# A change to a kernel

A Trainium2 kernel in raw Bass. Each change is traced through the code before it is run; then its result is given, and at the end why.

## The inputs

From the reference program:

~~~python
kernel_name = 'mk_lm_tower_d1_tok_ids256_r4_2f75c2'
~~~

The reference program's inputs, by name, type and shape:

~~~text
x: int32 [2, 1024]
L0_tok_emb_byte: float32 [64, 64]
L0_tok_hash_tables: float32 [4, 1024, 64]
L0_tok_Wq: float32 [64, 64]
L0_tok_bq: float32 [64]
L0_tok_conv_w: float32 [64, 1, 4]
L0_tok_conv_b: float32 [64]
L0_tok_Win: float32 [132, 128]
L0_tok_b_in: float32 [128]
L0_tok_Wg: float32 [128, 32]
L0_tok_bg: float32 [32]
L0_tok_Wi: float32 [128, 32]
L0_tok_bi: float32 [32]
L0_tok_Wo: float32 [32, 128]
L0_tok_bo: float32 [128]
L0_tok_ln_g: float32 [128]
L0_tok_ln_b: float32 [128]
L0_tok_mlp_w: float32 [3, 128, 128]
L0_tok_mlp_b: float32 [3, 128]
L0_tok_Wout: float32 [128, 64]
L0_tok_bout: float32 [64]
L0_attn_ln_gamma: float32 [64]
L0_attn_ln_beta: float32 [64]
L0_attn_Wq: float32 [64, 64]
L0_attn_bq: float32 [64]
L0_attn_Wk: float32 [64, 64]
L0_attn_bk: float32 [64]
L0_attn_Wv: float32 [64, 64]
L0_attn_bv: float32 [64]
L0_attn_Wpos: float32 [64, 64]
L0_attn_bpos: float32 [64]
L0_attn_Wo: float32 [64, 64]
L0_attn_bo: float32 [64]
L0_attn_u_bias: float32 [1, 4, 1, 16]
L0_attn_v_bias: float32 [1, 4, 1, 16]
L0_ffn_Wr: float32 [64, 8]
L0_ffn_br: float32 [8]
L0_ffn_W1: float32 [8, 64, 64]
L0_ffn_b1: float32 [8, 64]
L0_ffn_g1: float32 [8, 64]
L0_ffn_be1: float32 [8, 64]
L0_ffn_m1: float32 [8, 64]
L0_ffn_v1: float32 [8, 64]
L0_ffn_W2: float32 [8, 64, 64]
L0_ffn_b2: float32 [8, 64]
L0_ffn_g2: float32 [8, 64]
L0_ffn_be2: float32 [8, 64]
L0_ffn_m2: float32 [8, 64]
L0_ffn_v2: float32 [8, 64]
L0_ffn_Wo: float32 [8, 64, 64]
L0_ffn_bo: float32 [8, 64]
~~~

## The kernel

This version passes the check below. Parts that the changes do not touch are left out, as marked.

~~~python
from contextlib import ExitStack
import numpy as np
import concourse.bass as bass
from concourse import mybir
F32 = mybir.dt.float32
BF16 = mybir.dt.bfloat16
I32 = mybir.dt.int32
U32 = mybir.dt.uint32
ALU = mybir.AluOpType
ACT = mybir.ActivationFunctionType
AX = mybir.AxisListType
P = 128
B, T = 2, 1024
NT = T // P
NC = 2
CT = T // NC
TC = CT // P
V = 64
E = 64
H = 128
SS = 32
NW = 4
# ... lines 23 to 25 left out
KC = 4
SCH = 32
NQ = 4
QT = T // NQ
QG = QT // SCH
NL = 3
NH, HD = 4, 16
REL = 30
NR = 2 * REL + 1
HALF = 64
LPAD = HALF + 1
PW = 192
WIN = 192
EDGE = 32
NP6 = 96
NE, NPAIR = 8, 4
# ... lines 42 to 45 left out
QKG = ((0, 0), (0, 1), (1, 0), (0, 2), (2, 0), (1, 1))
UNITS = B * NC
STEPS = 16
# ... lines 49 to 57 stand in the diff
    ("weigh", UNITS - 1, 6), ("route", 0, 1), ("weigh", UNITS - 1, 7), ("kept", UNITS - 1), ("route", 0, 2),
    ("finish", UNITS - 1, 0), ("route", 0, 3), ("finish", UNITS - 1, 1), ("pair", 0), ("finish", UNITS - 1, 2), ("pair", 1),
    ("finish", UNITS - 1, 3), ("finish", UNITS - 1, 4), ("norm", 1, 0), ("pair", 2), ("norm", 1, 1), ("pair", 3),
    ("pair", 4), ("norm", 1, 2), ("pair", 5), ("route", 1, 1), ("pair", 6), ("route", 1, 2), ("route", 1, 3),
    *(("pair", g) for g in range(7, 2 * B * NPAIR)))
def order():
    steps = list(PROLOGUE)
    for t in range(STEPS * (UNITS + 1) + LAG):
# ... lines 66 to 77 left out
                steps.append(("finish", u, (4, 5, 8, 10, 11).index(k)))
        u = (t + 1 - LAG) // STEPS - 1
        if t == STEPS * (u + 1) + LAG - 1 and 0 <= u < UNITS:
# ... lines 81 to 88 stand in the diff
    power = [1]
    for _ in range(max(WINDOWS) - 1):
        power.append(power[-1] * BASE % MOD)
    band = np.zeros((P, 2, NW, P), np.float32)
    for k, w in enumerate(WINDOWS):
# ... lines 94 to 119 left out
def spans(pack):
    at, out = 0, {}
# ... lines 122 to 129 left out
def tower(nc, a):
    with ExitStack() as ctx:
        def sb(name, shape, dt=F32):
            return ctx.enter_context(nc.sbuf_tensor(name, shape, dt))
        made = {}
        def sem(name):
            if name not in made:
                made[name] = ctx.enter_context(nc.semaphore(name))
            return made[name]
        ps = ctx.enter_context(nc.psum_tensor("ps", [P, 8, 512], F32))
        bank = [ps[:, i, :] for i in range(8)]
        w128, w64, cols, rows = sb("w128", [P, N128]), sb("w64", [P, N64]), sb("cols", [P, NCOL]), sb("rows", [P, NROW])
        ident, band = sb("ident", [P, P]), sb("band", [P, 2, NW, P])
# ... lines 143 to 161 left out
        hT = sb("hT", [H, B * T])
        scan = sb("scan", [P, 6, QT])
        th, ga, gd, d0, d1, cum = (scan[:, i, :] for i in range(6))
# ... lines 165 to 167 left out
        endsf = sb("endsf", [SS, NQ, 2, QG])
        carry = sb("carry", [SS, 1 + NQ * QG])
        carryq = sb("carryq", [P, QG])
        bnc, bns = sb("bnc", [P, NC, TC, 6]), sb("bns", [P, NC, TC, 2])
        rs, rt, rv = sb("rs", [P, 32]), sb("rt", [P, 32]), sb("rv", [P, 32])
        xn = sb("xn", [P, NC, TC, H])
        act_s = sb("act_s", [H, NC, CT])
        qsc, qbi, vbi, bgh = sb("qsc", [P, 1]), sb("qbi", [P, 1]), sb("vbi", [E, 1]), sb("bgh", [P, 1])
        htok = sb("htok", [P, B * NT, E])
# ... lines 177 to 180 left out
        lnT = sb("lnT", [P, B * T])[:]
        qk32 = act_s[:].rearrange("p c t -> p (c t)")
        hfTf = hfT[:].rearrange("p b t -> p (b t)")
        qv, wT = hfTf[:, 0:T], hfTf[:, T:2 * T]
# ... lines 185 to 187 left out
        qst, kst = sb("qst", [P, B, NH, T], BF16), sb("kst", [P, B, NH, T], BF16)
        vt = sb("vt", [P, B, NT, NH, 32])
        pad = probf.rearrange("p (c n h w) -> p c n h w", c=NC, n=TC, h=NH)
        bias = sb("bias", [P, B, NT, NH, WIN])
        pend = sb("pend", [P, B, NT, NH, 2])
        mx = sb("mx", [P, B, NT, NH, 3])
# ... lines 194 to 205 left out
        bo8 = sb("bo8", [NE, E])
        rwm = sb("rwm", [P, TC])
        ff = bias[:, 0].rearrange("p n h w -> p (n h w)").rearrange("p (s t) -> p s t", t=CT)
        f1, f2, f3 = ff[:, 0:2], ff[:, 2:4], ff[:, 4:4 + NPAIR]
        wbc = (ff[:, 4 + NPAIR:4 + 2 * NPAIR], sb("wbc1", [P, NPAIR, CT])[:])
        spare = bias[:, 1].rearrange("p n h w -> p (n h w)").bitcast(I32)
        xrep, xsh = spare[0:V + NW, 0:B * T], spare[0:V + NW, B * T:2 * B * T]
        def c128(name):
            return w128[:, S128[name][0]:S128[name][1]]
        def c64(name, n=E):
            return w64[0:n, S64[name][0]:S64[name][1]]
        def col(name, i=0, n=P):
            return cols[0:n, SCOL[name][0] + i:SCOL[name][0] + i + 1]
# ... lines 219 to 223 left out
        def padding(c, at, to, of):
            rows_ = pad[:, c].rearrange("p n h w -> p (n h) w")
            return rows_[:, :, at:to], rows_[:, :, of:of + 1].to_broadcast([P, TC * NH, to - at])
        skew = a["skew"]
        block = ctx.enter_context(nc.Block())
        @block.sync
        def _(sp):
            def load(name, dst, src):
                sp.dma_start(dst, src).then_inc(sem(name), 16)
# ... lines 233 to 238 left out
            sp.wait_ge(sem("xsh_set"), 1)
# ... lines 240 to 246 left out
            load("ld_w", rows[:], a["rows"].to_broadcast([P, NROW]))
            load("ld_w", w128[:], a["w128"])
            load("ld_f", pair[:].rearrange("e a p -> e (a p)"), a["pair"])
            load("ld_f", bo8[:], a["bo8"])
            for b in range(B):
                for i in range(3):
# ... lines 253 to 265 stand in the diff
                    sp.wait_ge(sem("padded"), 2 * (i + 1))
# ... lines 267 to 284 stand in the diff
            for i, u in enumerate(EXPERT_UNITS):
                sp.wait_ge(sem("fin"), i + 1)
                sp.dma_start(a["out"][u // NC, (u % NC) * CT:(u % NC + 1) * CT, :].rearrange("(n p) e -> p n e", p=P),
                             fin[:, u * TC:(u + 1) * TC, :]).then_inc(sem("stored"), 16)
            sp.wait_ge(sem("stored"), 16 * 2 * B)
        @block.gpsimd
        def _(pool):
# ... lines 292 to 310 left out
            pool.wait_ge(sem("states"), NQ * B)
            nc.gpsimd.memset(w2bd, 0.0).then_inc(sem("w2_zero"), 1)
        @block.scalar
        def _(act):
            def af(out, in_, func, done, **kw):
                nc.scalar.activation(out, in_, func, **kw).then_inc(sem(done), 1)
            act.wait_ge(sem("ld_w"), 16 * 4)
            def windows(b, c):
                i = b * NC + c
                act.wait_ge(sem("sc_shift"), i + 1)
                af(sc[:].rearrange("p n k -> p (n k)"), sc[:].rearrange("p n k -> p (n k)"), ACT.Exp, "sc_exp",
                   scale=E ** -0.5)
            def hidden(b, c):
# ... lines 324 to 327 left out
                for half in range(2):
                    at = KC - 1 - half + c * CT
# ... lines 330 to 333 left out
                af(cf[:], bank[1][0:E, :], ACT.Silu, "cf", bias=col("conv_b", 0, E))
                act.wait_ge(sem("pe_h0"), i + 1)
                af(hT[:, i * CT:(i + 1) * CT], bank[3], ACT.Silu, "h0", bias=col("b_in"))
            def tail(b, k):
                if k == 0:
# ... lines 339 to 350 stand in the diff
                    if b and not l:
                        act.wait_ge(sem("parts"), 3 * b)
                    for c in range(NC):
                        i = (b * NL + l) * NC + c
# ... lines 355 to 391 stand in the diff
                        act.wait_ge(sem(f"skew_out{c}"), 16 * B)
                for e in (2 * (STEPS * u + j), 2 * (STEPS * u + j) + 1):
# ... lines 394 to 396 left out
                    af(prob[:, e % RING, :], bank[4 + e % 2], ACT.Exp, "exp")
# ... lines 398 to 419 left out
            def route(c, k):
# ... lines 421 to 426 left out
                elif k == 3:
                    for p in range(NPAIR):
                        act.wait_ge(sem("pe_wbc"), c * NPAIR + p + 1)
# ... lines 430 to 436 left out
            def pair_step(g):
# ... lines 438 to 444 left out
                if g >= 2:
                    act.wait_ge(sem("f3"), g - 1)
# ... lines 447 to 453 left out
        def _(dve):
            n_chain = [0]
            v = nc.vector
            def link(ins):
                n_chain[0] += 1
                ins.then_inc(sem("dve_chain"), 1)
                dve.wait_ge(sem("dve_chain"), n_chain[0])
# ... lines 461 to 487 left out
            v.tensor_copy(gtab[0:V, :], bank[2][0:V, 0:H]).then_inc(sem("tab"), 1)
            v.tensor_tensor(qtab[:], bank[2][0:V, H:H + E], row("bq")[0:V, :], ALU.add).then_inc(sem("tab"), 1)
# ... lines 490 to 494 left out
            for h in range(NH):
                v.tensor_scalar(posb[0:E, h, :], bank[2][0:E, 256:256 + NR], col("bpos", 0, E),
                                c64("heads")[:, h:h + 1], ALU.add, ALU.mult).then_inc(sem("tab"), 1)
            v.memset(posb[E:P], 0.0).then_inc(sem("tab"), 1)
            v.tensor_copy(identb[:], ident[:]).then_inc(sem("tab"), 1)
            v.tensor_scalar(nstart[:], c128("start"), -1.0, 1.0, ALU.mult, ALU.add).then_inc(sem("tab"), 1)
            v.tensor_scalar(bgh[:], col("bg"), 0.5, None, ALU.mult).then_inc(sem("tab"), 1)
            v.memset(qsc[0:E, :], 0.25).then_inc(sem("tab"), 1)
            v.memset(qsc[E:P, :], 1.0).then_inc(sem("tab"), 1)
            link(v.tensor_tensor(qbi[:], col("bqk"), col("u"), ALU.add))
            v.tensor_tensor(vbi[:], col("bqk", 0, E), col("v", 0, E), ALU.add).then_inc(sem("tabx"), 1)
            dve.wait_ge(sem("tabx"), 1)
            v.tensor_scalar(qbi[0:E, :], qbi[0:E, :], 0.25, None, ALU.mult).then_inc(sem("tab"), 1)
            v.tensor_scalar(vbi[:], vbi[:], 0.25, None, ALU.mult).then_inc(sem("tab"), 1)
# ... lines 509 to 518 left out
            def windows(b, c):
# ... lines 520 to 539 left out
                v.tensor_reduce(hf[:], prod[:].rearrange("p n k e -> p n e k"), AX.X, ALU.add).then_inc(sem("hf"), 1)
            def tail(b, k):
                if k == 0:
                    dve.wait_ge(sem("pe_gd"), b + 1)
                    hb = hT[:, b * T:(b + 1) * T]
# ... lines 545 to 551 stand in the diff
                    link(v.tensor_tensor(d0, ga, nstart[:], ALU.mult))
                    link(v.tensor_tensor_scan(cum, d0, d1, 0.0, ALU.mult, ALU.add))
                    link(v.tensor_scalar(d0, cum, 1e-8, None, ALU.max))
                    link(v.reciprocal(d0, d0))
                    link(v.tensor_tensor(d0, gd, d0, ALU.mult))
                    link(v.tensor_tensor_scan(cw[:], nstart[:], d0, 0.0, ALU.mult, ALU.add))
                    link(v.tensor_tensor(aw[:], cum, cw[:], ALU.mult))
                    v.tensor_copy(ends[:, 0, :], cum[:, SCH - 1::SCH])
                    v.tensor_copy(ends[:, 1, :], aw[:, SCH - 1::SCH]).then_inc(sem("ends"), 1)
                elif k == 1:
# ... lines 562 to 575 stand in the diff
                    if b:
                        dve.wait_ge(sem("pe_y"), NC * b)
                    for q in range(NQ):
                        r = slice(SS * q, SS * q + SS)
# ... lines 580 to 586 stand in the diff
                            last = v.bn_stats(bnc[:, c, n, :], y[c][:, n, :])
                    link(last)
# ... lines 589 to 596 left out
                    for c in range(NC):
                        for n in range(TC):
                            v.tensor_scalar(xn[:, c, n, :], y[c][:, n, :], bns[:, c, n, 0:1],
                                            rs[:, c * TC + n:c * TC + n + 1], ALU.subtract, ALU.mult
                                            ).then_inc(sem("xn"), 1)
                elif 5 <= k < 5 + NL:
                    for c in range(NC):
                        i = (b * NL + k - 5) * NC + c
                        h = hT[:, (b * NC + c) * CT:(b * NC + c + 1) * CT]
                        dve.wait_ge(sem("mlp_silu"), i + 1)
                        dve.wait_ge(sem("pe_mlp"), i + 1)
                        v.tensor_tensor(h, h, act_s[:, c, :], ALU.add).then_inc(sem("mlp_add"), 1)
                elif k == 5 + NL:
                    dve.wait_ge(sem("pe_out"), b + 1)
                    v.tensor_tensor(htok[:, b * NT:(b + 1) * NT, :], bank[4].rearrange("p (n e) -> p n e", n=NT),
                                    row("bout", NT), ALU.add).then_inc(sem("htok"), 1)
            over = lambda x: x.rearrange("p (b n o) -> p b n o", b=2, o=1).to_broadcast([P, 2, TC, E])
            la4, lc2 = la.rearrange("p (b n) e -> p b n e", b=2), lc[:].rearrange("p (b n) -> p b n", b=2)
            def center(i, h):
                if i:
                    dve.wait_ge(sem("pe_lnT"), NC * i)
                link(v.tensor_reduce(lc2, h, AX.X, ALU.add))
                link(v.tensor_scalar(lc[:], lc[:], 1.0 / E, None, ALU.mult))
                v.tensor_tensor(la4, h, over(lc[:]), ALU.subtract).then_inc(sem("centered"), 1)
            def scale(i, twice):
# ... lines 622 to 624 left out
                if twice:
                    link(v.tensor_scalar(rv[:, 0:NT], lc[:], (1.0 + EPS_LN) / E, EPS_LN + EPS_LN ** 2, ALU.mult, ALU.add))
                else:
                    link(v.tensor_scalar(rv[:, 0:NT], lc[:], 1.0 / E, EPS_LN, ALU.mult, ALU.add))
                rsqrt(rv[:, 0:NT], NT)
                v.tensor_tensor(la4, la4, over(rs[:, 0:NT]), ALU.mult).then_inc(sem("ln"), 1)
            def setup(b, k):
# ... lines 632 to 639 stand in the diff
                    v.tensor_copy(part[0][:], qk32).then_inc(sem("parts"), 1)
                    dve.wait_ge(sem("parts"), 3 * b + 1)
                    link(v.tensor_tensor(qk32, qk32, part[0][:], ALU.subtract))
                    v.tensor_copy(part[1][:], qk32).then_inc(sem("parts"), 1)
                    dve.wait_ge(sem("parts"), 3 * b + 2)
# ... lines 645 to 668 stand in the diff
                    v.tensor_reduce(mx[:, b, n, h, 2:3], s1024[:, hi:T], AX.X, ALU.max)
                o = lo - (t0 - EDGE)
                if i >= 2:
                    dve.wait_ge(sem("mx"), i - 1)
                v.tensor_tensor_reduce(out=junk[:, i % 2, 0:hi - lo], in0=s1024[:, lo:hi],
                                       in1=bias[:, b, n, h, o:o + hi - lo], scale=1.0, scalar=-3.0e38,
                                       op0=ALU.add, op1=ALU.max, accum_out=mx[:, b, n, h, 1:2]).then_inc(sem("mx"), 1)
                if j == STEPS - 1:
                    max_rows(u)
            def max_rows(u):
                b, c = divmod(u, NC)
                ns = slice(c * TC, (c + 1) * TC)
                far, m3 = pend[:, b, ns], mx[:, b, ns]
                dve.wait_ge(sem("mx"), 16 * (u + 1))
# ... lines 683 to 695 left out
            def normalize(u):
# ... lines 697 to 699 left out
                for n in range(TC):
                    v.tensor_tensor(ctxn[:, n].rearrange("p (h d) -> p h d", h=NH), t4[:, n, :, 0:HD],
                                    den[:, n].rearrange("p (h o) -> p h o", o=1).to_broadcast([P, NH, HD]),
                                    ALU.mult).then_inc(sem("ctxn"), 1)
            def residual(u):
# ... lines 705 to 707 left out
                v.tensor_tensor(h, h, bank[6][:, 0:TC * E].rearrange("p (n e) -> p n e", n=TC), ALU.add
                                ).then_inc(sem("htok"), 1)
# ... lines 710 to 714 left out
            def norm_step(c, k):
                if k == 0:
                    dve.wait_ge(sem("htok"), B + (B - 1) * NC + c + 1)
# ... lines 718 to 720 left out
            def route(c, k):
                if k == 1:
# ... lines 723 to 731 left out
                    link(v.tensor_reduce(rwm[:], rw, AX.X, ALU.add))
                    link(v.reciprocal(rwm[:], rwm[:]))
# ... lines 734 to 740 stand in the diff
            def pair_step(g):
# ... lines 742 to 750 stand in the diff
                     "norm": norm_step, "route": route, "pair": pair_step}
            for what, *at in order():
                if what in steps:
                    steps[what](*at)
        @block.tensor
        def _(pe):
            mm = nc.tensor.matmul
            def tr_(out, in_, n=P):
                return nc.tensor.transpose(out, in_, ident[0:n, 0:n])
            pe.wait_ge(sem("ld_ident"), 16)
            pe.wait_ge(sem("xf"), 1)
            tr_(bank[0][:, 0:B * NT], xf[:], B * NT).then_inc(sem("pe_x"), 1)
# ... lines 763 to 772 left out
            mm(bank[2][0:E, 256:256 + NR], c64("wpos"), c64("encT"), start=True, stop=True).then_inc(sem("pe_tab"), 1)
            pe.wait_ge(sem("tab"), 18)
            pe.wait_ge(sem("onehot"), 2)
            def windows(b, c):
                i = b * NC + c
                for q in ((0, 1) if i == 0 else (i + 1,) if i + 1 < B * NC else ()):
                    if q >= 2:
                        pe.wait_ge(sem("sc_shift"), q - 1)
                    for n in range(TC):
                        t0 = (q * TC + n) * P
                        last = mm(bank[q % 2 * 2][:, n * E:(n + 1) * E], onehot[0:V, t0:t0 + P], qtab[:], start=True, stop=True)
                    last.then_inc(sem("pe_q"), 1)
            def hidden(b, c):
# ... lines 786 to 801 left out
                mm(bank[3], c64("winh"), cf[:], start=False, stop=True).then_inc(sem("pe_h0"), 1)
            def tail(b, k):
                if k == 0:
                    pe.wait_ge(sem("h0"), NC * (b + 1))
                    if b:
# ... lines 807 to 825 stand in the diff
                    pe.wait_ge(sem("h_bo"), b + 1)
                    pe.wait_ge(sem("states"), NQ * (b + 1))
# ... lines 828 to 834 stand in the diff
                elif k == 4:
                    for c in range(NC):
# ... lines 837 to 858 stand in the diff
                    for n in range(NT):
                        last = mm(bank[4][:, n * E:(n + 1) * E], hT[:, b * T + n * P:b * T + (n + 1) * P], c128("wout"),
                                  start=True, stop=True)
                    last.then_inc(sem("pe_out"), 1)
            def ln_transposes(i, first):
                pe.wait_ge(sem("ln"), i + 1)
                for c in range(2):
                    for n in range(TC):
# ... lines 867 to 897 stand in the diff
                h, n = j % NH, c * TC + j // NH
                i = STEPS * u + j
# ... lines 900 to 911 stand in the diff
                b, c = divmod(u, NC)
                k, h = divmod(i, NH)
# ... lines 914 to 921 stand in the diff
                t0 = c * CT
                left, right = min(max(k * P, t0), t0 + CT), min(max((k + 1) * P, t0), t0 + CT)
                def product(rows_, s0, s1, q0, q1, at, stop):
                    return mm(o[at:at + s1 - s0, q0 - t0:q1 - t0], kst[0:rows_, b, h, s0:s1], qst[0:rows_, b, h, q0:q1],
# ... lines 926 to 946 left out
            def weigh(u, k):
# ... lines 948 to 951 left out
                for h in range(NH):
                    last = mm(bank[7][32 * h:32 * h + 32, :], vt[:, b, k, h, :], prob[:, ((u * NT + k) * NH + h) % RING, :],
                              start=(k == 0), stop=(k == NT - 1))
                last.then_inc(sem("pe_pv"), 1)
            def exps(u, j):
# ... lines 957 to 966 stand in the diff
                for h in range(NH):
                    for n in range(TC):
                        last = mm(bank[6][32 * h:32 * h + 9, n * P:(n + 1) * P],
# ... lines 970 to 994 left out
                        pe.wait_ge(sem("mx"), UNITS * STEPS)
                    ln_transposes(B + c, 4 * c)
            def route(c, k):
                if k == 1:
                    pe.wait_ge(sem("lnT"), 2 * (B + c + 1))
                    if c:
                        pe.wait_ge(sem("htok"), B + UNITS)
                    for n in range(TC):
                        o, t0 = bank[4 * c + 2][:, n * NE:(n + 1) * NE], c * CT + n * P
# ... lines 1004 to 1011 left out
                elif k == 3:
                    pe.wait_ge(sem("wT"), c + 1)
                    pe.wait_ge(sem("ld_f"), 16 * 4)
                    for p in range(NPAIR):
                        if p >= 2:
                            pe.wait_ge(sem("wbc"), NPAIR * c + p - 1)
                        mm(bank[4 * c + p % 2], pair[:, p, :], wT[:, c * CT:(c + 1) * CT], start=True, stop=True
                           ).then_inc(sem("pe_wbc"), 1)
            def first_layer(g):
                u, p = EXPERT_UNITS[g // NPAIR], g % NPAIR
                if g >= 2:
# ... lines 1023 to 1039 stand in the diff
                if g == 0:
                    pe.wait_ge(sem("wbc"), NPAIR)
                    first_layer(g)
                if g + 1 < UNITS * NPAIR:
                    first_layer(g + 1)
                pe.wait_ge(sem("f1"), g + 1)
# ... lines 1046 to 1055 stand in the diff
            for what, *at in order():
                if what in steps:
                    steps[what](*at)
def skewed(skew, b, ns, g):
    flat = skew[b, ns].rearrange("n h p c -> (n h) (p c)")
    at = HALF * g * PW + LPAD - 2
    return flat[:, at:at + HALF * (PW - 1)].rearrange("m (i c) -> i m c", c=PW - 1)[:, :, 0:2 * HALF]
def layout(inputs):
# ... lines 1064 to 1092 left out
    side = lambda pack, d: np.concatenate([d[n] for n, _ in pack], 1)
# ... lines 1094 to 1100 left out
def kernel(**inputs):
# ... lines 1102 to 1105 left out
    tensors = {k: nc.dram_tensor("in_" + k, v.shape, mybir.dt.from_np(v.dtype), kind="ExternalInput").ap()
               for k, v in arrays.items()}
    tensors["out"] = nc.dram_tensor("result", (B, T, E), F32, kind="ExternalOutput").ap()
    tensors["skew"] = nc.dram_tensor("skewed", (B, NT, NH, P, PW), F32).ap()
    tensors["parts"] = nc.dram_tensor("query_key_parts", (B, 3, 2, NH, HD, T), BF16).ap()
    tower(nc, tensors)
    return run_bass_kernel_spmd(nc, [{"in_" + k: v for k, v in arrays.items()}], core_ids=[0]).results[0]["result"]
~~~

## The check

Each version is built for the chip and then run in the instruction-level simulator with its race detector on. The run must end, and the outputs must be finite and agree with the reference within bounds. A version can fail by a data race, a semaphore race, a deadlock, NaN or inf, wrong values, a read of memory that it has not written, or a refusal by the build. The simulator fills memory that was never written with NaN and refuses most reads of bytes that still belong to an earlier tile.

## Change 1, to the kernel above

~~~diff
--- before.py
+++ after.py
@@ -49,9 +49,10 @@
 PROLOGUE = (
     ("windows", 0, 0), ("hidden", 0, 0), ("windows", 0, 1), ("hidden", 0, 1), ("tail", 0, 0), ("tail", 0, 1),
     ("tail", 0, 2), ("windows", 1, 0), ("tail", 0, 3), ("hidden", 1, 0), ("windows", 1, 1), ("tail", 0, 4), ("tail", 0, 5),
-    ("tail", 0, 6), ("hidden", 1, 1), ("tail", 0, 7), ("tail", 0, 8), ("tail", 1, 0), ("setup", 0, 0), ("tail", 1, 1),
-    ("setup", 0, 1), ("tail", 1, 2), ("setup", 0, 2), ("setup", 0, 3), *(("tail", 1, k) for k in range(3, 9)))
-BESIDE = {1 + 2 * k: (("setup", 1, k),) for k in range(4)} | {
+    ("tail", 0, 6), ("hidden", 1, 1), ("tail", 0, 7), ("tail", 0, 8), ("setup", 0, 0), ("setup", 0, 1), ("tail", 1, 0),
+    ("setup", 0, 2), ("setup", 0, 3), ("setup", 0, 4), ("tail", 1, 1), ("setup", 0, 5), ("setup", 0, 6), ("tail", 1, 2),
+    ("tail", 1, 3), ("tail", 1, 4))
+BESIDE = {k: (("tail", 1, 5 + k),) for k in range(4)} | {4 + k: (("setup", 1, k),) for k in range(7)} | {
     STEPS * UNITS + LAG + 12: (("norm", 0, 0),), STEPS * UNITS + LAG + 13: (("norm", 0, 1),),
     STEPS * UNITS + LAG + 15: (("norm", 0, 2),)}
 EPILOGUE = (
@@ -81,8 +82,10 @@
             steps.append(("rows", u))
         steps += BESIDE.get(t, ())
     return (*steps, *EPILOGUE)
-def tail_bank(b, k):
-    return 0 if b and k <= 5 else 4
+def tower_bank(b):
+    return 0 if b else 4
+def max_bank(u):
+    return 0 if u else 4
 def f2_bank(g):
     return 2 if g < B * NPAIR or g % 2 else 6
 def constants():
@@ -253,13 +256,15 @@
                     sp.wait_ge(sem("parts"), 3 * b + i + 1)
                     sp.dma_start(a["parts"][b, i].rearrange("s h d t -> (s h d) t"), part[i][:]
                                  ).then_inc(sem(f"part_out{i}"), 16)
-                for i in range(3):
-                    sp.wait_ge(sem(f"part_out{i}"), 16 * (b + 1))
-                    for g, pair_ in enumerate(QKG):
-                        for side, st in enumerate((qst, kst)):
-                            if pair_[side] == i:
-                                load(f"stacked{b}", st[HD * g:HD * g + HD, b, :, :],
-                                     a["parts"][b, i, side].rearrange("h d t -> d h t"))
+                def stack(parts):
+                    for i in parts:
+                        sp.wait_ge(sem(f"part_out{i}"), 16 * (b + 1))
+                        for g, pair_ in enumerate(QKG):
+                            for side, st in enumerate((qst, kst)):
+                                if pair_[side] == i:
+                                    load(f"stacked{b}", st[HD * g:HD * g + HD, b, :, :],
+                                         a["parts"][b, i, side].rearrange("h d t -> d h t"))
+                stack((0,))
                 for c in range(NC):
                     i = b * NC + c
                     ns = slice(c * TC, (c + 1) * TC)
@@ -267,18 +272,13 @@
                     sp.wait_ge(sem("padmid"), TC * (i + 1))
                     sp.dma_start(skew[b, ns].rearrange("n h p c -> p (n h) c"),
                                  pad[:, c].rearrange("p n h c -> p (n h) c")).then_inc(sem(f"skew_out{c}"), 16)
-                for c in range(NC):
-                    ns = slice(c * TC, (c + 1) * TC)
+                    if c == 0:
+                        stack((1, 2))
                     sp.wait_ge(sem(f"skew_out{c}"), 16 * (b + 1))
                     for g in range(2):
-                        rows_, half = slice(HALF * g, HALF * g + HALF), bias[HALF * g:HALF * g + HALF, b, ns]
-                        half = half.rearrange("p n h w -> p (n h) w")
+                        half = bias[HALF * g:HALF * g + HALF, b, ns].rearrange("p n h w -> p (n h) w")
                         sp.dma_start(half[:, :, HALF * g:HALF * g + 2 * HALF], skewed(skew, b, ns, g)
-                                     ).then_inc(sem(f"biased{b}"), 16)
-                        at = LPAD + NR if g == 0 else 0
-                        sp.dma_start(half[:, :, 2 * HALF:WIN] if g == 0 else half[:, :, 0:HALF],
-                                     skew[b, ns].rearrange("n h p c -> p (n h) c")[rows_, :, at:at + HALF]
-                                     ).then_inc(sem(f"biased{b}"), 16)
+                                     ).then_inc(sem(f"biased{i}"), 16)
             sp.wait_ge(sem("w2_zero"), 1)
             for e in range(2):
                 load("ld_f", w2bd[E * e:E * e + E, :, E * e:E * e + E], a["w2"][e])
@@ -339,12 +339,12 @@
                     act.wait_ge(sem("pe_gd"), b + 1)
                     if b:
                         act.wait_ge(sem("ends"), b)
-                    af(th, bank[tail_bank(b, k)][:, 0:QT], ACT.Tanh, "th", bias=bgh[:], scale=0.5)
+                    af(th, bank[tower_bank(b)][:, 0:QT], ACT.Tanh, "th", bias=bgh[:], scale=0.5)
                 elif k == 4:
                     for c in range(NC):
                         i = b * NC + c
                         act.wait_ge(sem("pe_xnT"), i + 1)
-                        af(hT[:, i * CT:(i + 1) * CT], bank[tail_bank(b, k) + c], ACT.Identity, "hn", scale=col("ln_g"),
+                        af(hT[:, i * CT:(i + 1) * CT], bank[tower_bank(b) + c], ACT.Identity, "hn", scale=col("ln_g"),
                            bias=col("ln_b"))
                 elif 5 <= k < 5 + NL:
                     l = k - 5
@@ -355,37 +355,45 @@
                         act.wait_ge(sem("pe_mlp"), i + 1)
                         if i >= NC:
                             act.wait_ge(sem("mlp_add"), i - 1)
-                        af(act_s[:, c, :], bank[tail_bank(b, k) + 2 - 2 * (l % 2) + c], ACT.Silu, "mlp_silu", bias=col("mlp_b", l))
+                        af(act_s[:, c, :], bank[tower_bank(b) + 2 - 2 * (l % 2) + c], ACT.Silu, "mlp_silu", bias=col("mlp_b", l))
             def square(i):
                 act.wait_ge(sem("centered"), i + 1)
                 af(lb.rearrange("p n e -> p (n e)"), la.rearrange("p n e -> p (n e)"), ACT.Square, "squared")
             def setup(b, k):
                 if k == 0:
                     square(b)
+                elif k == 2:
                     for c in range(NC):
                         i = b * NC + c
                         act.wait_ge(sem("pe_lnT"), i + 1)
-                        af(lnT[0:E, i * CT:(i + 1) * CT], bank[6 + c][0:E, :], ACT.Identity, "lnT",
+                        af(lnT[0:E, i * CT:(i + 1) * CT], bank[tower_bank(b) + 2 + c][0:E, :], ACT.Identity, "lnT",
                            scale=col("gamma", 0, E), bias=col("beta", 0, E))
-                elif k == 1:
+                elif k == 3:
                     for c in range(NC):
                         act.wait_ge(sem("pe_qk"), b * NC + c + 1)
-                        af(qk32[:, c * CT:(c + 1) * CT], bank[4 + c], ACT.Identity, "qk32", scale=qsc[:], bias=qbi[:])
+                        af(qk32[:, c * CT:(c + 1) * CT], bank[tower_bank(b) + c], ACT.Identity, "qk32", scale=qsc[:],
+                           bias=qbi[:])
                     if b:
                         act.wait_ge(sem("pe_pos"), b * NT)
                     for c in range(NC):
-                        af(qv[0:E, c * CT:(c + 1) * CT], bank[4 + c][0:E, :], ACT.Identity, "qv", scale=0.25, bias=vbi[:])
-                else:
-                    c = k - 2
+                        af(qv[0:E, c * CT:(c + 1) * CT], bank[tower_bank(b) + c][0:E, :], ACT.Identity, "qv", scale=0.25,
+                           bias=vbi[:])
+                elif k >= 5:
+                    c = k - 5
                     if b:
                         act.wait_ge(sem(f"skew_out{c}"), 16 * b)
                     for n in range(c * TC, (c + 1) * TC):
                         act.wait_ge(sem("pe_pos"), b * NT + n + 1)
                         af(pad[:, c, n % TC, :, LPAD:LPAD + NR],
-                           bank[4 + n % 2][:, 0:NH * NR].rearrange("p (h r) -> p h r", h=NH), ACT.Copy, "padmid")
+                           bank[tower_bank(b) + n % 2][:, 0:NH * NR].rearrange("p (h r) -> p h r", h=NH), ACT.Copy, "padmid")
                     act.wait_ge(sem("padmid"), b * NT + (c + 1) * TC)
                     af(*padding(c, 0, LPAD, LPAD), ACT.Copy, "padded")
                     af(*padding(c, LPAD + NR, PW, LPAD + NR - 1), ACT.Copy, "padded")
+                    for g, at, of in ((0, 2 * HALF, LPAD + NR - 1), (1, 0, LPAD)):
+                        r = slice(HALF * g, HALF * g + HALF)
+                        corner = bias[r, b, c * TC:(c + 1) * TC].rearrange("p n h w -> p (n h) w")[:, :, at:at + HALF]
+                        score = pad[r, c].rearrange("p n h w -> p (n h) w")[:, :, of:of + 1]
+                        af(corner, score.to_broadcast([HALF, TC * NH, HALF]), ACT.Copy, "corners")
             def exps(u, j):
                 if u == 0 and j == 0:
                     for c in range(NC):
@@ -545,7 +553,7 @@
                     v.tensor_scalar(hb, hb, col("bo"), None, ALU.add).then_inc(sem("h_bo"), 1)
                     dve.wait_ge(sem("th"), b + 1)
                     link(v.tensor_scalar(ga, th, -0.5, 0.5, ALU.mult, ALU.add))
-                    link(v.scalar_tensor_tensor(gd, bank[tail_bank(b, k)][:, QT:2 * QT], col("bi"), ga, ALU.add, ALU.mult))
+                    link(v.scalar_tensor_tensor(gd, bank[tower_bank(b)][:, QT:2 * QT], col("bi"), ga, ALU.add, ALU.mult))
                     link(v.tensor_scalar(ga, th, 0.5, 0.5, ALU.mult, ALU.add))
                     link(v.tensor_scalar(ga, ga, 1e-6, None, ALU.max))
                     link(v.tensor_tensor(d1, ga, c128("start"), ALU.mult))
@@ -562,14 +570,14 @@
                     dve.wait_ge(sem("pe_ends"), b + 1)
                     if b:
                         dve.wait_ge(sem("pe_carry"), b)
-                    link(v.tensor_copy(endsf[:].rearrange("p q a g -> p (q a g)"), bank[tail_bank(b, k) + 2][0:SS, 0:NQ * 2 * QG]))
+                    link(v.tensor_copy(endsf[:].rearrange("p q a g -> p (q a g)"), bank[tower_bank(b) + 2][0:SS, 0:NQ * 2 * QG]))
                     for q in range(NQ):
                         link(v.tensor_tensor_scan(carry[:, 1 + q * QG:1 + (q + 1) * QG], endsf[:, q, 0, :],
                                                   endsf[:, q, 1, :], carry[:, q * QG:q * QG + 1], ALU.mult, ALU.add))
                     dve.sem_inc(sem("carry"), 1)
                 elif k == 2:
                     dve.wait_ge(sem("pe_carry"), b + 1)
-                    link(v.tensor_copy(carryq[:], bank[tail_bank(b, k) + 2][:, 128:128 + QG]))
+                    link(v.tensor_copy(carryq[:], bank[tower_bank(b) + 2][:, 128:128 + QG]))
                     link(v.tensor_tensor(cw[:].rearrange("p (g t) -> p g t", g=QG), cum.rearrange("p (g t) -> p g t", g=QG),
                                          carryq[:].rearrange("p (g o) -> p g o", o=1).to_broadcast([P, QG, SCH]),
                                          ALU.mult))
@@ -580,7 +588,7 @@
                         v.tensor_tensor(states[r, q * QT:(q + 1) * QT], cw[r, :], aw[r, :], ALU.add
                                         ).then_inc(sem("states"), 1)
                 elif k == 3:
-                    y = [bank[tail_bank(b, k) + 2 + c].rearrange("p (n f) -> p n f", n=TC) for c in range(NC)]
+                    y = [bank[tower_bank(b) + 2 + c].rearrange("p (n f) -> p n f", n=TC) for c in range(NC)]
                     for c in range(NC):
                         dve.wait_ge(sem("pe_y"), b * NC + c + 1)
                         for n in range(TC):
@@ -632,8 +640,9 @@
                 if k == 0:
                     dve.wait_ge(sem("htok"), b + 1)
                     center(b, htok[:, b * NT:(b + 1) * NT, :].rearrange("p (c n) e -> p c n e", c=NC))
+                elif k == 1:
                     scale(b, True)
-                elif k == 1:
+                elif k == 4:
                     dve.wait_ge(sem("qk32"), NC * (b + 1))
                     if b:
                         dve.wait_ge(sem("stacked0"), 16 * 12)
@@ -645,24 +654,25 @@
                     v.tensor_tensor(part[2][:], qk32, part[1][:], ALU.subtract).then_inc(sem("parts"), 1)
                     dve.wait_ge(sem("pe_v"), b + 1)
                     dve.wait_ge(sem("st_set"), 3)
-                    v.tensor_tensor(vt[:, b, :, :, 0:HD], bank[6].rearrange("p (n h d) -> p n h d", n=NT, h=NH),
+                    v.tensor_tensor(vt[:, b, :, :, 0:HD], bank[tower_bank(b) + 2].rearrange("p (n h d) -> p n h d", n=NT, h=NH),
                                     rows[:, SROW["bv"][0]:SROW["bv"][1]].rearrange("p (o h d) -> p o h d", o=1, h=NH)
                                     .to_broadcast([P, NT, NH, HD]), ALU.add).then_inc(sem("vt"), 1)
-                elif k == 2:
+                elif k == 5:
                     dve.wait_ge(sem("pe_far"), b + 1)
-                    v.tensor_copy(pend[:, b].rearrange("p n h f -> p (n h f)"), bank[7][:, 0:NT * NH * 2]
+                    v.tensor_copy(pend[:, b].rearrange("p n h f -> p (n h f)"), bank[tower_bank(b) + 3][:, 0:NT * NH * 2]
                                   ).then_inc(sem("far"), 1)
             def region_max(u, j):
                 b, c = divmod(u, NC)
-                if c == 0 and j == 0:
-                    dve.wait_ge(sem(f"biased{b}"), 16 * 4 * NC)
+                if j == 0:
+                    dve.wait_ge(sem(f"biased{u}"), 16 * 2)
+                    dve.wait_ge(sem("corners"), 2 * (u + 1))
                     dve.wait_ge(sem("far"), b + 1)
                 h, n = j % NH, c * TC + j // NH
                 i = STEPS * u + j
                 t0 = n * P
                 lo, hi = max(0, t0 - EDGE), min(T, t0 - EDGE + WIN)
                 dve.wait_ge(sem("pe_m"), i + 1)
-                s1024 = ps[:, 2 * (i % 2):2 * (i % 2) + 2, :].rearrange("p a t -> p (a t)")
+                s1024 = ps[:, max_bank(u) + 2 * (i % 2):max_bank(u) + 2 * (i % 2) + 2, :].rearrange("p a t -> p (a t)")
                 if lo:
                     v.tensor_reduce(mx[:, b, n, h, 0:1], s1024[:, 0:lo], AX.X, ALU.max)
                 if hi < T:
@@ -734,7 +744,7 @@
                     v.tensor_tensor(rw, rw, over, ALU.mult).then_inc(sem("rw"), 1)
             def combine(e):
                 u = EXPERT_UNITS[e]
-                dve.wait_ge(sem("pe_f3"), e + 1)
+                dve.wait_ge(sem("pe_f3"), NPAIR * (e + 1))
                 v.tensor_tensor(fin[:, u * TC:(u + 1) * TC, :], htok[:, u * TC:(u + 1) * TC, :],
                                 bank[3][:, 0:TC * E].rearrange("p (n e) -> p n e", n=TC), ALU.add
                                 ).then_inc(sem("fin"), 1)
@@ -742,9 +752,11 @@
                 e, p = divmod(g, NPAIR)
                 dve.wait_ge(sem("wbc"), NPAIR * (e // B) + p + 1)
                 dve.wait_ge(sem("f2"), g + 1)
+                if e:
+                    dve.wait_ge(sem("pe_f3"), g - NPAIR + 1)
+                v.tensor_tensor(f3[:, p, :], f2[:, g % 2, :], wbc[e // B][:, p, :], ALU.mult).then_inc(sem("f3"), 1)
                 if e and not p:
                     combine(e - 1)
-                v.tensor_tensor(f3[:, p, :], f2[:, g % 2, :], wbc[e // B][:, p, :], ALU.mult).then_inc(sem("f3"), 1)
                 if g == UNITS * NPAIR - 1:
                     combine(e)
             steps = {"windows": windows, "tail": tail, "setup": setup, "maxima": region_max, "finish": finish,
@@ -807,19 +819,19 @@
                         pe.wait_ge(sem("sc_shift"), NC * B)
                     for o, w in ((0, "wg"), (QT, "wi")):
                         for q in range(NQ):
-                            last = mm(bank[tail_bank(b, k)][SS * q:SS * q + SS, o:o + QT], c128(w),
+                            last = mm(bank[tower_bank(b)][SS * q:SS * q + SS, o:o + QT], c128(w),
                                       hT[:, b * T + q * QT:b * T + (q + 1) * QT], start=True, stop=True)
                     last.then_inc(sem("pe_gd"), 1)
                 elif k == 1:
                     pe.wait_ge(sem("ends"), b + 1)
                     for q in range(NQ):
-                        last = mm(bank[tail_bank(b, k) + 2][0:SS, q * 2 * QG:(q + 1) * 2 * QG], ident[:, SS * q:SS * q + SS],
+                        last = mm(bank[tower_bank(b) + 2][0:SS, q * 2 * QG:(q + 1) * 2 * QG], ident[:, SS * q:SS * q + SS],
                                   ends[:].rearrange("p a g -> p (a g)"), start=True, stop=True)
                     last.then_inc(sem("pe_ends"), 1)
                 elif k == 2:
                     pe.wait_ge(sem("carry"), b + 1)
                     for q in range(NQ):
-                        last = mm(bank[tail_bank(b, k) + 2][SS * q:SS * q + SS, 128:128 + QG], ident[0:SS, 0:SS],
+                        last = mm(bank[tower_bank(b) + 2][SS * q:SS * q + SS, 128:128 + QG], ident[0:SS, 0:SS],
                                   carry[:, q * QG:(q + 1) * QG], start=True, stop=True)
                     last.then_inc(sem("pe_carry"), 1)
                 elif k == 3:
@@ -828,7 +840,7 @@
                     for c in range(NC):
                         for n in range(TC):
                             t0 = c * CT + n * P
-                            o = bank[tail_bank(b, k) + 2 + c][:, n * H:(n + 1) * H]
+                            o = bank[tower_bank(b) + 2 + c][:, n * H:(n + 1) * H]
                             mm(o, hT[:, b * T + t0:b * T + t0 + P], ident[:], start=True, stop=False)
                             last = mm(o, states[:, t0:t0 + P], c128("wo4"), start=False, stop=True)
                         last.then_inc(sem("pe_y"), 1)
@@ -837,22 +849,17 @@
                         i = b * NC + c
                         pe.wait_ge(sem("xn"), TC * (i + 1))
                         for n in range(TC):
-                            last = tr_(bank[tail_bank(b, k) + c][:, n * P:(n + 1) * P], xn[:, c, n, :])
+                            last = tr_(bank[tower_bank(b) + c][:, n * P:(n + 1) * P], xn[:, c, n, :])
                         last.then_inc(sem("pe_xnT"), 1)
                 elif k < 5 + NL:
                     l = k - 5
-                    if b and l == 1:
-                        pe.wait_ge(sem("padmid"), NT)
-                    if b and l == 2:
-                        pe.wait_ge(sem("vt"), 1)
-                        pe.wait_ge(sem("far"), 1)
                     for c in range(NC):
                         i = b * NC + c
                         if l:
                             pe.wait_ge(sem("mlp_add"), (b * NL + l - 1) * NC + c + 1)
                         else:
                             pe.wait_ge(sem("hn"), i + 1)
-                        mm(bank[tail_bank(b, k) + 2 - 2 * (l % 2) + c], c128("mlp")[:, l * H:(l + 1) * H], hT[:, i * CT:(i + 1) * CT],
+                        mm(bank[tower_bank(b) + 2 - 2 * (l % 2) + c], c128("mlp")[:, l * H:(l + 1) * H], hT[:, i * CT:(i + 1) * CT],
                            start=True, stop=True).then_inc(sem("pe_mlp"), 1)
                 else:
                     pe.wait_ge(sem("mlp_add"), NL * NC * (b + 1))
@@ -867,31 +874,32 @@
                         last = tr_(bank[first + c][0:E, n * P:(n + 1) * P], la[:, c * TC + n, :])
                     last.then_inc(sem("pe_lnT"), 1)
             def setup(b, k):
-                if k == 0:
-                    ln_transposes(b, 6)
-                elif k == 1:
+                if k == 2:
+                    ln_transposes(b, tower_bank(b) + 2)
+                elif k == 3:
                     pe.wait_ge(sem("lnT_zero"), 1)
                     for c in range(NC):
                         i = b * NC + c
                         pe.wait_ge(sem("lnT"), i + 1)
-                        mm(bank[4 + c], c64("aqk", P), lnT[:, i * CT:(i + 1) * CT], start=True, stop=True
+                        mm(bank[tower_bank(b) + c], c64("aqk", P), lnT[:, i * CT:(i + 1) * CT], start=True, stop=True
                            ).then_inc(sem("pe_qk"), 1)
+                elif k == 4:
                     for n in range(NT):
-                        last = mm(bank[6][:, n * E:(n + 1) * E], lnT[:, b * T + n * P:b * T + (n + 1) * P], c64("av", P),
-                                  start=True, stop=True)
+                        last = mm(bank[tower_bank(b) + 2][:, n * E:(n + 1) * E], lnT[:, b * T + n * P:b * T + (n + 1) * P],
+                                  c64("av", P), start=True, stop=True)
                     last.then_inc(sem("pe_v"), 1)
-                else:
-                    c = k - 2
+                elif k >= 5:
+                    c = k - 5
                     if not c:
                         pe.wait_ge(sem("qv"), NC * (b + 1))
                         for n in range(NT):
-                            last = mm(bank[7][:, n * 2 * NH:(n + 1) * 2 * NH], qv[:, n * P:(n + 1) * P],
+                            last = mm(bank[tower_bank(b) + 3][:, n * 2 * NH:(n + 1) * 2 * NH], qv[:, n * P:(n + 1) * P],
                                       posb[:, :, 0::NR - 1], start=True, stop=True)
                         last.then_inc(sem("pe_far"), 1)
                     for n in range(c * TC, (c + 1) * TC):
                         if n >= 2:
                             pe.wait_ge(sem("padmid"), b * NT + n - 1)
-                        mm(bank[4 + n % 2][:, 0:NH * NR], qv[:, n * P:(n + 1) * P],
+                        mm(bank[tower_bank(b) + n % 2][:, 0:NH * NR], qv[:, n * P:(n + 1) * P],
                            posb[:].rearrange("e h r -> e (h r)"), start=True, stop=True).then_inc(sem("pe_pos"), 1)
             def max_scores(u, j):
                 b, c = divmod(u, NC)
@@ -900,12 +908,14 @@
                 if c == 0 and j == 0:
                     pe.wait_ge(sem(f"stacked{b}"), 16 * 12)
                     pe.wait_ge(sem("st_set"), 3)
-                if i == 0:
-                    pe.wait_ge(sem("mlp_silu"), NC * (NL + 1))
+                if u <= 1 and j == 0:
+                    pe.wait_ge(sem("vt"), u + 1)
+                    pe.wait_ge(sem("far"), u + 1)
+                    pe.wait_ge(sem("padmid"), NT * (u + 1))
                 if i >= 2:
                     pe.wait_ge(sem("mx"), i - 1)
                 for a_ in range(2):
-                    last = mm(bank[2 * (i % 2) + a_], qst[0:NP6, b, h, n * P:(n + 1) * P],
+                    last = mm(bank[max_bank(u) + 2 * (i % 2) + a_], qst[0:NP6, b, h, n * P:(n + 1) * P],
                               kst[0:NP6, b, h, a_ * 512:(a_ + 1) * 512], start=True, stop=True)
                 last.then_inc(sem("pe_m"), 1)
             def key_scores(u, i):
@@ -914,8 +924,9 @@
                 e = u * NT * NH + i
                 if i < NH:
                     pe.wait_ge(sem("rows_in"), NH * u + i + 1)
-                if c == 0 and i == 0:
-                    pe.wait_ge(sem(f"biased{b}"), 16 * 4 * NC)
+                if i == 0:
+                    pe.wait_ge(sem(f"biased{u}"), 16 * 2)
+                    pe.wait_ge(sem("corners"), 2 * (u + 1))
                 if e >= 2:
                     pe.wait_ge(sem("exp"), e - 1)
                 o = bank[4 + e % 2]
@@ -957,10 +968,6 @@
                 key_scores(u, 2 * j)
                 key_scores(u, 2 * j + 1)
             def rows(u):
-                if u == 0:
-                    pe.wait_ge(sem("vt"), B)
-                    pe.wait_ge(sem("far"), B)
-                    pe.wait_ge(sem("padmid"), B * NT)
                 if u >= 2:
                     pe.wait_ge(sem("htok"), B + u - 1)
                 pe.wait_ge(sem("tp"), u + 1)
@@ -1023,17 +1030,18 @@
                     pe.wait_ge(sem("f1"), g - 1)
                 mm(bank[g % 2], c64("w1", P)[:, p * P:(p + 1) * P], lnT[:, u * CT:(u + 1) * CT],
                    start=True, stop=True).then_inc(sem("pe_f1"), 1)
-            def third_layer(e):
+            def third_layer(g):
+                e, p = divmod(g, NPAIR)
                 t0 = EXPERT_UNITS[e] % NC * CT
-                pe.wait_ge(sem("f3"), NPAIR * (e + 1))
-                if e:
+                pe.wait_ge(sem("f3"), g + 1)
+                if e and not p:
                     pe.wait_ge(sem("fin"), e)
                 for n in range(TC):
                     o = bank[3][:, n * E:(n + 1) * E]
-                    mm(o, wT[0:NE, t0 + n * P:t0 + (n + 1) * P], bo8[:], start=True, stop=False)
-                    for p in range(NPAIR):
-                        last = mm(o, f3[:, p, n * P:(n + 1) * P], c128("fwo")[:, p * E:(p + 1) * E],
-                                  start=False, stop=(p == NPAIR - 1))
+                    if not p:
+                        mm(o, wT[0:NE, t0 + n * P:t0 + (n + 1) * P], bo8[:], start=True, stop=False)
+                    last = mm(o, f3[:, p, n * P:(n + 1) * P], c128("fwo")[:, p * E:(p + 1) * E],
+                              start=False, stop=(p == NPAIR - 1))
                 last.then_inc(sem("pe_f3"), 1)
             def pair_step(g):
                 e, p = divmod(g, NPAIR)
@@ -1046,10 +1054,10 @@
                 if g:
                     pe.wait_ge(sem("f2"), g)
                 mm(bank[f2_bank(g)], w2bd[:, p, :], f1[:, g % 2, :], start=True, stop=True).then_inc(sem("pe_f2"), 1)
-                if e and not p:
-                    third_layer(e - 1)
+                if g:
+                    third_layer(g - 1)
                 if g == UNITS * NPAIR - 1:
-                    third_layer(e)
+                    third_layer(g)
             steps = {"windows": windows, "hidden": hidden, "tail": tail, "setup": setup, "maxima": max_scores,
                      "exps": exps, "rows": rows, "weigh": weigh, "finish": finish, "norm": norm_step, "route": route,
                      "pair": pair_step}
~~~

### Trace

1. The hunks, in order.
 - PROLOGUE and BESIDE: tails (1,5) to (1,8) move to t = 0..3. `setup` splits into 7 steps, with (1,0) to (1,6) at t = 4..10.
 - `tail_bank` becomes `tower_bank(b)` (4 for b=0, 0 for b=1). `max_bank(u)` is 4 for u=0, else 0.
 - sync: `stack` is split into parts, the two corner DMAs of `bias` go, and the semaphore is now `biased{i}` per unit.
 - ACT: banks go by tower, setup keys change, and corner copies pad→bias increment `corners`.
 - DVE: banks in tail and setup, `region_max` waits and bank, `combine` count, and f3 reordered before `combine`.
 - PE: banks. The tail's l==1 and l==2 waits are removed. `max_scores` swaps its `mlp_silu` wait for vt/far/padmid at u<=1. `key_scores` waits per unit, and the u == 0 waits in `rows` are removed.
 - PE: `third_layer` now runs per pair g, on bank 3.

2. Corner copies. For g=0, partitions 0..63 and bias columns 128..191 come from pad column 125. For g=1, partitions 64..127 and columns 0..63 come from column 65. The DMA writes columns 0..127 for g=0 and 64..191 for g=1, so the writes are disjoint and together cover 192. Both pad sources are padmid columns, and `act.wait_ge(sem("padmid"), b * NT + (c + 1) * TC)` precedes them. The operands are SBUF on ACT with start partitions 0 and 64. Each unit adds 2 to `corners`, matching `2 * (u + 1)`.

3. `biased{i}`: two DMAs of 16 per unit give 32, and the readers wait for `16 * 2`. The full count is required and only that unit's two DMAs feed it, so no partial fill can pass it.

4. Stacking: QKG has six pairs and two sides, hence 12 loads on `stacked{b}`. `stack((0,))` plus `stack((1, 2))` issue all 12, and the wait is `16 * 12`. The skew store for c=0 is issued between them and waits only on padded and padmid. Those come from ACT setup 5, which needs pe_pos and, at b=1, `skew_out{c}` 16 from b=0. No cycle appears.

5. Unit 1 maxima use banks 0..3, which tower 1 used. `pe.wait_ge(sem("vt"), u + 1)`, far 2 and padmid 16 come before j=0 of u=1. The readers of banks 0..1 (padmid), 2 (vt) and 3 (far) are then finished. For u=0 the same waits at 1, 1 and 8 cover setup 0 in banks 4..7. This is also why the removed tail waits can go: tower 1 no longer touches banks 4..7 through `tower_bank`.

6. Does every access of tower 1 go through `tower_bank`? Tail k=8 does not. PE still has `last = mm(bank[4][:, n * E:(n + 1) * E], hT[...]`, and DVE still has `bank[4].rearrange("p (n e) -> p n e", n=NT)`, for both b. With b=0 these run in the prologue. With b=1, `BESIDE` places ("tail", 1, 8) at t=3, while unit 0 maxima use banks `4 + 2 * (i % 2)` and the next one.
 The line that appends maxima is left out. The new `max_bank`, its unit-0 waits and the BESIDE entries for t=0..10 fit one maximum per t, placed before BESIDE.

7. Queue order on PE around there:
 - t=2: max_scores(0,2) into banks 4,5, then tail(1,7).
 - t=3: max_scores(0,3) into banks 6,7, then tail(1,8) into bank 4 after `pe.wait_ge(sem("mlp_add"), NL * NC * (b + 1))`, which is 12.
 - t=4: max_scores(0,4) into banks 4,5 after `pe.wait_ge(sem("mx"), i - 1)`, which is mx >= 3.
 On DVE: region_max(0,2) (mx=3), tail(1,7) (mlp_add=12), region_max(0,3) (mx=4), tail(1,8) with `dve.wait_ge(sem("pe_out"), b + 1)` and the read of bank 4, then region_max(0,4).

8. Is the tail's write safe against the earlier reader? mlp_add=12 comes after region_max(0,2) in the strict FIFO of DVE, so the j=2 scores in bank 4 have been read. That direction closes.

9. Is the htok read safe against max_scores(0,4)? Its only applicable wait is mx >= 3, and region_max(0,2) met that before mlp_add reached 12. The vt/far/padmid waits apply only at j=0. PE therefore goes straight from the `pe_out` matmuls to overwriting bank 4 with scores. DVE begins its read of that bank only once pe_out is 2. Nothing makes PE wait for `htok` here: the next link comes only after max_scores(0,4). PE write and DVE read of bank 4, all quadrants, are unordered. The Trainium skill's PSUM page says that such an overlap of two engines in one bank and quadrant raises a collision and is not arbitrated.

10. If maxima were placed after BESIDE at the same t, would this vanish? PE would run tail(1,8) and then max_scores(0,3) in banks 6,7, followed by max_scores(0,4). DVE would run the htok read before region_max(0,3), while i=4 still waits only for mx 3. At that point region_max(0,2) could precede the htok read, so the gap stays in either placement.

11. Expert end, semaphores: f3 at g waits `pe_f3 >= g - 3`, which is the reader of the same p slot. combine(e-1) waits `NPAIR * e`, reached by third_layer(4e-1), issued in PE pair_step(4e). third_layer(4e) waits fin >= e, given by combine(e-1), which needs nothing later. No deadlock.

12. Expert end, accumulation: at p=0 the loop over n does a `start=True` matmul for n=0, then 1, 2, 3, all in bank 3 on the same 128 partitions. Each start clears the written bits of the whole bank, per the Trainium skill's PSUM page. After p=0 only the columns of n=3 (192..255) have bits set. At p=1 the `start=False` matmuls on n=0..2 find clear bits and overwrite, losing bias and pair 0. At p=2 and p=3 they add. Formerly each n's group finished before the next start. Three quarters of the tokens lose these terms, a finite error.

13. Weighing. Two faults remain. The bank 4 conflict between the DVE htok read and max_scores(0,4) arises early in the run and depends on no lucky timing: PE has no wait between the two groups of matmuls. The lost partial sums arise only in the expert epilogue and show at the output comparison. The race detector should meet the bank 4 conflict first, so the forecast is a data race, with wrong values behind it.

Verdict before the run: it fails with a data race (chance of passing: 3 in 100).

### Result

The version failed with a data race.

~~~text
PsumBankConflict: PSUM bank conflict (core 0): DVE READ(ps) and the earlier PE WRITE(ps) both use PSUM bank 4, partitions 0-31, and nothing orders them: the earlier instruction is PE instruction #226 and engine DVE is only synchronized with PE instructions through #225.
Prior Instruction I-2519 :  PE Matmult wait:S[mx]>=3 out=[dt.float32@ps_set+2048:[[4096, 128], [1, 512]]] in=[dt.bfloat16@kst_set:[[8192, 96], [1, 512]], dt.bfloat16@qst_set+128:[[8192, 96], [1, 128]]] start_tensor_calc=True stop_tensor_calc=True tile_size=(128, 128) tile_position=(0, 0) 
Current Instruction I-1583 : DVE TensorTensor wait:S[pe_out]>=2 out=[dt.float32@htok_set+512:[[1024, 128], [1, 512]]] in=[dt.float32@ps_set+2048:[[4096, 128], [1, 512]], dt.float32@rows_set+64:[[264, 128], [0, 8], [1, 64]]] op=AluOpType.add  update:S[htok]++1
~~~

## Trying a fix

Steps 6 and 9 found it: I-2519, the PE score matmul waiting `mx` >= 3, is max_scores(0,4); I-1583, waiting `pe_out` >= 2, is tail (1,8)'s literal `bank[4]` read. Both sides need `tower_bank(b)`. Step 12's lost sums need one bank-clearing start.

~~~diff
--- before.py
+++ after.py
@@ -617,5 +617,5 @@
                 elif k == 5 + NL:
                     dve.wait_ge(sem("pe_out"), b + 1)
-                    v.tensor_tensor(htok[:, b * NT:(b + 1) * NT, :], bank[4].rearrange("p (n e) -> p n e", n=NT),
+                    v.tensor_tensor(htok[:, b * NT:(b + 1) * NT, :], bank[tower_bank(b)].rearrange("p (n e) -> p n e", n=NT),
                                     row("bout", NT), ALU.add).then_inc(sem("htok"), 1)
             over = lambda x: x.rearrange("p (b n o) -> p b n o", b=2, o=1).to_broadcast([P, 2, TC, E])
@@ -865,5 +865,5 @@
                     pe.wait_ge(sem("mlp_add"), NL * NC * (b + 1))
                     for n in range(NT):
-                        last = mm(bank[4][:, n * E:(n + 1) * E], hT[:, b * T + n * P:b * T + (n + 1) * P], c128("wout"),
+                        last = mm(bank[tower_bank(b)][:, n * E:(n + 1) * E], hT[:, b * T + n * P:b * T + (n + 1) * P], c128("wout"),
                                   start=True, stop=True)
                     last.then_inc(sem("pe_out"), 1)
@@ -1040,5 +1040,5 @@
                     o = bank[3][:, n * E:(n + 1) * E]
                     if not p:
-                        mm(o, wT[0:NE, t0 + n * P:t0 + (n + 1) * P], bo8[:], start=True, stop=False)
+                        mm(o, wT[0:NE, t0 + n * P:t0 + (n + 1) * P], bo8[:], start=(n == 0), stop=False)
                     last = mm(o, f3[:, p, n * P:(n + 1) * P], c128("fwo")[:, p * E:(p + 1) * E],
                               start=False, stop=(p == NPAIR - 1))
~~~

Tower 1's output moves to bank 0: `mlp_add` >= 12 covers its last layer-1 reader, and `ln` orders the htok read before setup(1,3) rewrites it. In `third_layer`, n=0 clears bank 3 once; n=1..3 overwrite clear columns, and later pairs add. No count changes. The remaining risk is a reuse in left-out lines, such as a routing matmul in bank 3 or a shared buffer, hidden by the first conflict. Chance of passing: 83 in 100.

The patched version stopped with an error in the simulator.

~~~text
RuntimeError: I-3785: start=False matmul into ps outside an open accumulation group in that PSUM bank (none started, already stopped, or the data belongs to another group): missing start=True?
~~~

### A second try, on top of the first

The first fault, the race on bank 4, shows no more; the first patch fell short in `third_layer`. I-3785 is a start=False matmul outside an open accumulation group, and the id alone does not say which n or p. The printed lines give a certain break: at p=3 each of the four n sends `stop=(p == NPAIR - 1)`. The n=0 matmul therefore stops the group that the single start opened, and n=1 follows with `start=False` on a stopped group. The p=0 matmuls of n=1..3 also write columns which that start never covered. The repair tried here has one start over all TC * E = 256 columns and one stop on the last matmul. `w2bd[0:E, :, E:2 * E]` supplies 4 * 64 = 256 zero columns: `w2_zero` precedes its diagonal loads, and `ld_f` >= 64 covers both.

~~~diff
--- before.py
+++ after.py
@@ -1037,10 +1037,12 @@
                 if e and not p:
                     pe.wait_ge(sem("fin"), e)
+                if not p:
+                    mm(bank[3][:, 0:TC * E], ident[0:E, :], w2bd[0:E, :, E:2 * E], start=True, stop=False)
                 for n in range(TC):
                     o = bank[3][:, n * E:(n + 1) * E]
                     if not p:
-                        mm(o, wT[0:NE, t0 + n * P:t0 + (n + 1) * P], bo8[:], start=(n == 0), stop=False)
+                        mm(o, wT[0:NE, t0 + n * P:t0 + (n + 1) * P], bo8[:], start=False, stop=False)
                     last = mm(o, f3[:, p, n * P:(n + 1) * P], c128("fwo")[:, p * E:(p + 1) * E],
-                              start=False, stop=(p == NPAIR - 1))
+                              start=False, stop=(p == NPAIR - 1 and n == TC - 1))
                 last.then_inc(sem("pe_f3"), 1)
             def pair_step(g):
~~~

Each unit's bank 3 group now starts once over 256 zeroed columns, takes bias and four pairs by addition, and stops once before `combine` reads it. The zero product adds nothing to the sums, and `pe_f3` still rises once per pair. Risks are a left-out matmul in bank 3 between pairs, and the new operand's three-dimensional pattern, which `posb[:, :, 0::NR - 1]` already has a precedent for. Both look small. Chance of passing: 85 in 100.

The patched version passed the check.

The patched version passed; it was not run on a chip. It cures both faults and gives up no overlap. The second try's reading that columns "which that start never covered" are a break is false as a rule of the chip: by the Trainium skill's PSUM page the start clears the whole bank's bits, and clear columns are overwritten. The zero matmul adds work that this rule does not need. The message names neither n nor p, so it stays open whether I-3785 is the matmul after the first stop at p=3 or an earlier one.

## Why change 1 failed

The rule, that two engines may not touch one bank and quadrant unordered, stands in the message and on the Trainium skill's PSUM page. By that page a run on the chip goes wrong if they overlap, with an error and wrong data, and the scores may also replace the projection before it is read. Before the change, unit 0's maxima stayed in banks 0..3, so the literal `bank[4]` of the last tail step met none of them.

The second fault has two rules. On the chip a start clears the written bits of its whole bank in the quadrants it writes, so where column groups are interleaved there, no start may come while another group's partial sum is still to be added to. Before the change each n finished its group before the next start. The simulator also refuses a `start=False` matmul like these once the group in its bank and quadrants has been stopped. By the same page the stop flag has no observable effect on the chip, so moving the stop to the last matmul serves the check, while the single start mends the sums.

The trace in hindsight. The forecast was right. Steps 6, 7 and 9 decided it. The placement of maxima in `order()` rested on left-out lines; the message settles that the i=4 matmul follows. One sentence of step 13 is false as written: PE does have a wait between the two groups of matmuls, mx >= 3, as step 9 and the message say. It is already met by then and does not cover the read, so the verdict stands. Step 12 named the second fault, the repeated `start=True` in bank 3; the patched version has one start per unit there, so it lacks it. That the old form gives wrong values is not run. Step 13's sentence that the lost sums show "at the output comparison" is false for the check: change 1's form also sends a stop for each n at p=3, and by the later message the simulator refuses, at the latest, the `start=False` matmul that follows such a stop, before any outputs are compared. On the chip the loss would show only in the values. The trace did not foresee that a single start also needs a single stop, which the simulator asks for.

To carry over. When a change moves a phase to other PSUM banks through a helper so that it can run beside another phase, search that phase for literal bank numbers and check what orders each reader before the other phase's next write. When a change interleaves accumulation groups in one bank and quadrant, let no start fall between another group's partial sums; one start before all of them does this. For the simulator, let the stop also come after the last of them.
